# A change to a kernel

A Trainium2 kernel in raw Bass. Each change is traced through the code before it is run; then its result is given, and at the end why.

## The inputs

The reference program's inputs, by name, type and shape:

~~~text
L0_attn_hidden_states: float32 [1, 2048, 1024]
L0_attn_wq: float32 [1024, 1024]
L0_attn_bq: float32 [1024]
L0_attn_wk: float32 [1024, 1024]
L0_attn_bk: float32 [1024]
L0_attn_wv: float32 [1024, 1024]
L0_attn_bv: float32 [1024]
L0_attn_wl: float32 [1024, 1024]
L0_attn_bl: float32 [1024]
L0_ffn_w1: float32 [2752, 1024]
L0_ffn_w2: float32 [2752, 1024]
L0_ffn_w3: float32 [1024, 2752]
~~~

## The kernel

This version passes the check below. Parts that the changes do not touch are left out, as marked.

~~~python
from contextlib import ExitStack
import numpy as np
import concourse.bass as bass
from concourse import mybir
F32 = mybir.dt.float32
F16 = mybir.dt.float16
I32 = mybir.dt.int32
I8 = mybir.dt.int8
ALU = mybir.AluOpType
ACT = mybir.ActivationFunctionType
AX = mybir.AxisListType
ALL_MAX = bass.bass_isa.ReduceOp.max
P = 128
QUAD = 32
BANK = 512
EPS = 1e-5
X_SCALE = 2.0 ** 10
TINY = 2.0 ** -60
EXPONENT_BITS = 0x7F800000
BLOCK = 64
NF4 = np.array([-1.0, -0.6961928009986877, -0.5250730514526367, -0.39491748809814453,
                -0.28444138169288635, -0.18477343022823334, -0.09105003625154495, 0.0,
# ... lines 23 to 25 left out
LEVELS = len(NF4) - 1
BOUNDS = (NF4[:-1] + NF4[1:]) * np.float32(0.5)
def strict_compare(bound):
    b = np.float64(bound)
    middle = (b + np.float64(np.nextafter(bound, np.float32(2.0)))) / 2
    best = None
    for k in range(2000):
        scale = np.float32(1.0 + k * 2.0 ** -23)
        bias = np.float32(np.float64(scale) * middle)
        off = abs(np.float64(bias) / np.float64(scale) - middle)
        if best is None or off < best[0]:
            best = (off, float(scale), -float(bias))
    return best[1], best[2]
COMPARE = [strict_compare(b) for b in BOUNDS]
GRID = 2.0 ** 25
HALF_STEP = [float(np.round((np.float64(NF4[i + 1]) - np.float64(NF4[i])) / 2 * GRID) / GRID)
             for i in range(LEVELS)]
SIGN_RING = 5
class Count:
    def __init__(self, sem):
        self.sem, self.base, self.off = sem, 0, 0
    def at(self, base):
        self.base, self.off = base, 0
    def mark(self, ins):
        self.off += 1
        return ins.then_inc(self.sem, 1)
    def wait(self, eng):
        eng.wait_ge(self.sem, self.base + self.off)
def layer(nc, x, wq, bq, wk, bk, wv, bv, w1, w2, w3, out):
    TOK, E = x.shape[-2:]
    FF = w1.shape[0]
    HD = QUAD
    HEADS = E // HD
    C = E // P
    T = TOK // P
    SB = TOK // BANK
    FT = FF // P
    REST = FF - FT * P
    NB = E // BLOCK
    HALVES = E // BANK
    GROUP = 2
    UNITS = 3 * (FT + 1)
    x_dram = x.rearrange("a s e -> (a s) e")
    x1_dram = nc.dram_tensor("x1", [TOK, E], F32).ap()
    x2_hi_dram = nc.dram_tensor("x2_hi_dram", [TOK, E], F16).ap()
    x2_lo_dram = nc.dram_tensor("x2_lo_dram", [TOK, E], F16).ap()
    with ExitStack() as whole:
        def sem(name):
            return whole.enter_context(nc.semaphore(name))
        def keep(name, shape, dt=F32):
            return whole.enter_context(nc.sbuf_tensor(name, shape, dt))
        bank = whole.enter_context(nc.psum_tensor("bank", [P, 8, BANK], F32))
        ident = keep("ident", [P, P])
        compare_bias = keep("compare_bias", [P, LEVELS])
# ... lines 80 to 84 left out
        inv_pow2 = keep("inv_pow2", [P, 4])
        w_scale = keep("w_scale", [P, 4])
        un_scale = keep("un_scale", [P, 4])
        stats = keep("stats", [P, 2, 6])
        mean_var = keep("mean_var", [P, 2])
        var_eps = keep("var_eps", [P, 1])
        rstd = keep("rstd", [P, 1])
        row_max = keep("row_max", [P, QUAD])
        row_sum = keep("row_sum", [P, QUAD])
        inv_sum = keep("inv_sum", [P, QUAD])
        consts_set = sem("consts_set")
        dve_seq = sem("dve_seq")
        attend_sync, attend_gpsimd, attend_vector, attend_scalar, attend_tensor, ff_raw = attention(nc, locals())
        feed_sync, feed_gpsimd, feed_vector, feed_scalar, feed_tensor = feed_forward(nc, locals())
        def both(attend_program, feed_program, eng):
            feed = feed_program(eng)
            attend_program(eng, feed)
            for _ in feed:
                pass
        with nc.Block() as block:
            @block.sync
            def _(sp):
                both(attend_sync, feed_sync, sp)
            @block.gpsimd
            def _(pool):
                both(attend_gpsimd, feed_gpsimd, pool)
            @block.vector
            def _(dve):
                both(attend_vector, feed_vector, dve)
            @block.scalar
            def _(act):
                both(attend_scalar, feed_scalar, act)
            @block.tensor
            def _(pe):
                both(attend_tensor, feed_tensor, pe)
def attention(nc, g):
    C, T, E, NB, FT, REST, HEADS, HD, HALVES = (g[k] for k in "C T E NB FT REST HEADS HD HALVES".split())
    bank, ident, sem = g["bank"], g["ident"], g["sem"]
    top, top_all, pow2, inv_pow2, w_scale, un_scale = (g[k] for k in "top top_all pow2 inv_pow2 w_scale un_scale".split())
    stats, mean_var, var_eps, rstd = (g[k] for k in "stats mean_var var_eps rstd".split())
    row_max, row_sum, inv_sum, absmax = (g[k] for k in "row_max row_sum inv_sum absmax".split())
    power, compare_bias, consts_set, dve_seq = (g[k] for k in "power compare_bias consts_set dve_seq".split())
    x_dram, x1_dram, x2_hi_dram, x2_lo_dram = (g[k] for k in "x_dram x1_dram x2_hi_dram x2_lo_dram".split())
    w_qkv = [g["wq"], g["wk"], g["wv"]]
    b_qkv = [g["bq"], g["bk"], g["bv"]]
    w1, w2, w3 = g["w1"], g["w2"], g["w3"]
    seq = Count(dve_seq)
    with ExitStack() as mine:
        def sb(name, shape, dt=F32):
            return mine.enter_context(nc.sbuf_tensor(name, shape, dt))
        wT_hi = sb("wT_hi", [P, 3, C, E], F16)
        wT_lo = sb("wT_lo", [P, 3, C, E], F16)
        LOADS = 8
        lo_sums = sb("lo_sums", [P, 3 * C])
        lo_sum = sb("lo_sum", [P, 2])
        with nc.sbuf_tensor("w_raw0", [P, C, E], F32) as w_raw0:
            pass
        bias = sb("bias", [P, 3, E])
        x_nat = sb("x_nat", [P, 2, E])
        x_res = sb("x_res", [P, E])
        xT_hi = sb("xT_hi", [P, 2, C, P], F16)
        xT_lo = sb("xT_lo", [P, 2, C, P], F16)
        TURN = 6
        w_in = [[sem(f"w_in{m}_{k}") for k in range(LOADS)] for m in range(3)]
        w_seen = sem("w_seen")
        lo_looked = sem("lo_looked")
        lo_sum_ready = sem("lo_sum_ready")
        lo_known = sem("lo_known")
        local_max = sem("local_max")
        global_max = sem("global_max")
        scale_set = sem("scale_set")
        w_turned = sem("w_turned")
        w_hi_done = sem("w_hi_done")
        w_lo_done = sem("w_lo_done")
        bias_in = sem("bias_in")
# ... lines 160 to 168 left out
        def load_x(sp, n, slot):
            sp.dma_start(x_nat[:, slot], x_dram[bass.ds(n * P, P), :]).then_inc(x_in[slot], 16)
        def load_res(sp, n):
            sp.dma_start(x_res[:], x_dram[bass.ds(n * P, P), :]).then_inc(res_in, 16)
        def moments(dve, rows, part, mv, ve, ready):
            for h in range(2):
                last = nc.vector.bn_stats(part[:, h], rows[:, h * BANK:(h + 1) * BANK])
            seq.mark(last)
            seq.wait(dve)
            dve.sem_inc(held, 1)
            seq.mark(nc.vector.bn_aggr(mv[:], part[:].rearrange("p h s -> p (h s)")))
            seq.wait(dve)
            nc.vector.tensor_scalar(ve[:], mv[:, 1:2], EPS, None, ALU.add).then_inc(ready, 1)
        def norm_stats(dve, n, slot, loaded):
            dve.wait_ge(x_in[slot], 16 * loaded)
            moments(dve, x_nat[:, slot], stats, mean_var, var_eps, var_ready)
        def inv_std(pool, n):
            pool.wait_ge(var_ready, n + 1)
            nc.gpsimd.tensor_tensor(rstd[:], var_eps[:], power[:, 0:1], ALU.pow).then_inc(rstd_ready, 1)
        def norm_apply(dve, n, slot):
            dve.wait_ge(rstd_ready, n + 1)
            nc.vector.tensor_scalar(x_nat[:, slot], x_nat[:, slot], mean_var[:, 0:1], rstd[:, 0:1],
                                    ALU.subtract, ALU.mult).then_inc(normed, 1)
        def turn(rows, done):
            for h in range(2):
                for c in range(4 * h, 4 * h + 4):
                    last = nc.tensor.transpose(bank[:, TURN + h, (c % 4) * P:(c % 4 + 1) * P], rows[:, c * P:(c + 1) * P], ident[:])
                last.then_inc(done, 1)
        def split_hi(act, n, hi, turned, hi_done):
            for h in range(2):
                act.wait_ge(turned, 2 * n + h + 1)
                nc.scalar.activation(hi[:, 4 * h:4 * h + 4].rearrange("p c s -> p (c s)"), bank[:, TURN + h],
                                     ACT.Copy, scale=X_SCALE).then_inc(hi_done, 1)
        def split_lo(dve, n, lo, hi, hi_done, lo_done):
            for h in range(2):
                dve.wait_ge(hi_done, 2 * n + h + 1)
                nc.vector.scalar_tensor_tensor(lo[:, 4 * h:4 * h + 4].rearrange("p c s -> p (c s)"), bank[:, TURN + h], X_SCALE,
                                               hi[:, 4 * h:4 * h + 4].rearrange("p c s -> p (c s)"),
                                               ALU.mult, ALU.subtract).then_inc(lo_done, 1)
        RING = 4
        FILLS = C * 2
        PART = C // LOADS
        LOOKS = {4 + k: k for k in range(LOADS)}
        SCALE = 13
        STATS, NORM = 4, 8
        with (nc.sbuf_tensor("w_raw1", [P, C, E], F32) as w_raw1, nc.sbuf_tensor("w_raw2", [P, C, E], F32) as w_raw2,
              nc.sbuf_tensor("part_max", [P, 3, LOADS], F32) as part_max,
              nc.sbuf_tensor("lo_abs", [P, E], F16) as lo_abs, nc.Block() as block):
            w_raw = [w_raw0, w_raw1, w_raw2]
            @block.sync
            def _(sp):
                for m in range(3):
                    rows = w_qkv[m].rearrange("(t p) d -> p t d", p=P)
                    for k in range(LOADS):
                        part = slice(k * PART, (k + 1) * PART)
                        sp.dma_start(w_raw[m][:, part], rows[:, part]).then_inc(w_in[m][k], 16)
                sp.wait_ge(w_turned, FILLS)
                load_x(sp, 0, 0)
                load_x(sp, 1, 1)
                for m in range(3):
                    sp.dma_start(bias[:, m], b_qkv[m].rearrange("(o n) -> o n", o=1).to_broadcast([P, E])).then_inc(bias_in, 16)
                load_res(sp, 0)
            @block.gpsimd
            def _(pool):
                pool.memset(ident[:], 0.0).then_inc(consts_set, 1)
                pool.memset(absmax[:], 0.0).then_inc(consts_set, 1)
                pool.memset(power[:, 0:1], -0.5).then_inc(consts_set, 1)
                pool.memset(power[:, 1:2], 0.5).then_inc(consts_set, 1)
                for i in range(LEVELS):
                    pool.memset(compare_bias[:, i:i + 1], COMPARE[i][1]).then_inc(consts_set, 1)
                pool.wait_ge(consts_set, 1)
                pool.affine_select(out=ident[:], in_=ident[:], compare_op=ALU.not_equal, fill=1.0, base=0,
                                   pattern=[[-1, P]], channel_multiplier=1).then_inc(consts_set, 1)
                for m in range(3):
                    pool.wait_ge(local_max, m + 1)
                    nc.gpsimd.partition_all_reduce(top_all[:, m:m + 1], top[:, m:m + 1], P, ALL_MAX).then_inc(global_max, 1)
                inv_std(pool, 0)
                pool.wait_ge(lo_sum_ready, 1)
                nc.gpsimd.partition_all_reduce(lo_sum[:, 1:2], lo_sum[:, 0:1], P, ALL_MAX).then_inc(lo_known, 1)
            @block.vector
            def _(dve):
                def look(m, k):
                    dve.wait_ge(w_in[m][k], 16)
                    nc.vector.tensor_reduce(part_max[:, m, k:k + 1], w_raw[m][:, k * PART:(k + 1) * PART].rearrange("p t d -> p (t d)"),
                                            AX.X, ALU.max, apply_absolute_value=True).then_inc(w_seen, 1)
                    if k == LOADS - 1:
                        dve.wait_ge(w_seen, LOADS * (m + 1))
                        nc.vector.tensor_reduce(top[:, m:m + 1], part_max[:, m], AX.X, ALU.max).then_inc(local_max, 1)
                def find_scale(m):
                    col = slice(m, m + 1)
                    dve.wait_ge(global_max, m + 1)
                    seq.mark(nc.vector.tensor_scalar(pow2[:, col], top_all[:, col], TINY, None, ALU.max))
                    seq.wait(dve)
                    seq.mark(nc.vector.tensor_scalar(pow2[:, col].bitcast(I32), pow2[:, col].bitcast(I32),
                                                     EXPONENT_BITS, None, ALU.bitwise_and))
                    seq.wait(dve)
                    seq.mark(nc.vector.reciprocal(inv_pow2[:, col], pow2[:, col]))
                    seq.mark(nc.vector.tensor_scalar(un_scale[:, col], pow2[:, col], 2.0 ** -14 / X_SCALE, None, ALU.mult))
                    seq.wait(dve)
                    nc.vector.tensor_scalar(w_scale[:, col], inv_pow2[:, col], 2.0 ** 14, None, ALU.mult).then_inc(scale_set, 1)
                for k in range(LOADS):
                    look(0, k)
                find_scale(0)
                for m in range(3):
                    dve.wait_ge(scale_set, m + 1)
                    for f in range(FILLS):
                        n = m * FILLS + f
                        c, half = f // 2, f % 2
                        dst = (slice(None), m, c, slice(half * BANK, half * BANK + BANK))
                        dve.wait_ge(w_hi_done, n + 1)
                        nc.vector.scalar_tensor_tensor(wT_lo[dst], bank[:, n % RING], w_scale[:, m:m + 1], wT_hi[dst],
                                                       ALU.mult, ALU.subtract).then_inc(w_lo_done, 1)
                        if m < 2 and f in LOOKS:
                            look(m + 1, LOOKS[f])
                        elif m < 2 and f == SCALE:
                            find_scale(m + 1)
                        elif m == 2 and f == STATS:
                            norm_stats(dve, 0, 0, 1)
                        elif m == 2 and f == NORM:
                            norm_apply(dve, 0, 0)
                split_lo(dve, 0, xT_lo[:, 0], xT_hi[:, 0], x_hi_done, x_lo_done)
                dve.wait_ge(lo_looked, 3 * C)
                nc.vector.tensor_reduce(lo_sum[:, 0:1], lo_sums[:], AX.X, ALU.max).then_inc(lo_sum_ready, 1)
            @block.scalar
            def _(act):
                def look_at_lo(q):
                    act.wait_ge(w_lo_done, 2 * q + 2)
                    if q > 0:
                        act.wait_ge(lo_looked, q)
                    nc.scalar.activation(lo_abs[:], wT_lo[:, q // C, q % C], ACT.Abs,
                                         accum_out=lo_sums[:, q:q + 1]).then_inc(lo_looked, 1)
                for m in range(3):
                    act.wait_ge(scale_set, m + 1)
                    for f in range(FILLS):
                        n = m * FILLS + f
                        c, half = f // 2, f % 2
                        act.wait_ge(w_turned, n + 1)
                        nc.scalar.activation(wT_hi[:, m, c, half * BANK:half * BANK + BANK], bank[:, n % RING],
                                             ACT.Copy, scale=w_scale[:, m:m + 1]).then_inc(w_hi_done, 1)
                        if half == 1 and n > 1:
                            look_at_lo(n // 2 - 1)
                split_hi(act, 0, xT_hi[:, 0], x_turned, x_hi_done)
                look_at_lo(3 * C - 1)
            @block.tensor
            def _(pe):
                pe.wait_ge(consts_set, 5 + LEVELS)
                for m in range(3):
                    for k in range(LOADS):
                        pe.wait_ge(w_in[m][k], 16)
                    for f in range(FILLS):
                        n = m * FILLS + f
                        c, half = f // 2, f % 2
                        if n >= RING:
                            pe.wait_ge(w_lo_done, n - RING + 1)
                        for j in range(BANK // P):
                            t = half * (BANK // P) + j
                            last = nc.tensor.transpose(bank[:, n % RING, j * P:(j + 1) * P],
                                                       w_raw[m][:, t, c * P:(c + 1) * P], ident[:])
                        last.then_inc(w_turned, 1)
                pe.wait_ge(normed, 1)
                turn(x_nat[:, 0], x_turned)
        x2_hi = sb("x2_hi", [P, C, P], F16)
        x2_lo = sb("x2_lo", [P, C, P], F16)
        qkv = sb("qkv", [P, 3, E])
        qT = sb("qT", [P, QUAD, HEADS])
        kT = sb("kT", [P, QUAD, HEADS])
        vT = sb("vT", [P, QUAD, HD])
        q_diag = sb("q_diag", [P, QUAD, P])
        p_diag = sb("p_diag", [P, QUAD, P])
        probs = sb("probs", [P, QUAD, HEADS])
        flipped = sb("flipped", [P, E])
        ff_raw = sb("ff_raw", [P, E])
        stats2 = sb("stats2", [P, 2, 6])
        mean_var2 = sb("mean_var2", [P, 2])
        var_eps2 = sb("var_eps2", [P, 1])
        rstd2 = sb("rstd2", [P, 1])
        diag_zero = sem("diag_zero")
# ... lines 346 to 348 left out
        q_placed = sem("q_placed")
        k_ready = sem("k_ready")
        v_ready = sem("v_ready")
# ... lines 352 to 360 left out
        x1_out = sem("x1_out")
# ... lines 362 to 367 left out
        x2_out = sem("x2_out")
        ff_in = sem("ff_in")
        absmax_done = sem("absmax_done")
        PROJ_RING = 4
# ... lines 372 to 375 left out
        LOOP = (T - 4) // 2
        MARKS = 7
        def all_steps(eng, step, feed):
            first_steps(step)
            middle_steps(eng, step, feed)
            last_steps(step, feed)
        def first_steps(step):
            step(0, 0, None, attend=False, end=False)
            step(1, 1, None, end=False)
        def middle_steps(eng, step, feed):
            with eng.Fori(0, LOOP) as it:
                for u in range(2):
                    step(it * 2 + 2 + u, u, it)
            step(T - 2, 0, None)
            step(T - 1, 1, None, normalize=False, feed=feed)
        def last_steps(step, feed):
            step(T, 0, None, project=False, normalize=False, feed=feed)
            step(T + 1, 1, None, project=False, normalize=False, attend=False, feed=feed)
        IN_LOOP = (5, 4)
        assert FT == 2 + 3 * LOOP + 1 and REST
        def looks(n, u, it):
            if it is not None:
                places = [u * IN_LOOP[0] + k for k in range(IN_LOOP[u])]
                return [(it * 3 + 2 + q // 3, q % 3, it * 9 + 6 + q, P) for q in places]
            tiles = {0: (0,), 1: (1,), T - 2: (FT - 1, FT)}.get(n, ())
            return [(tile, m, tile * 3 + m, P if tile < FT else REST) for tile in tiles for m in range(3)]
        def sync(sp, feed):
            def load_ff(tile, m, j, rows):
                first = tile * P
                sp.wait_ge(absmax_done, j + 1)
                if m == 2:
                    sp.sem_inc(held, 1)
                if m < 2:
                    sp.dma_start(ff_raw[0:rows], (w1, w2)[m][bass.ds(first, rows), :]).then_inc(ff_in, 16)
                else:
                    sp.dma_start(ff_raw[:, 0:C * rows].rearrange("p (t h) -> p t h", t=C),
                                 w3.rearrange("(t p) h -> p t h", p=P)[:, :, bass.ds(first, rows)]).then_inc(ff_in, 16)
            def step(n, u, it, project=True, normalize=True, attend=True, end=True, feed=None):
                todo = looks(n, u, it)
                if feed and attend and not project:
                    sp.wait_ge(projected, 6 * n)
                    sp.wait_ge(evacuated, 6 * n)
                    next(feed)
                if normalize and not (it is None and n + 2 >= T):
                    sp.wait_ge(x_turned, 2 * n + 2)
                    load_x(sp, n + 2, u)
                for look in todo[:1]:
                    load_ff(*look)
                if end:
                    sp.wait_ge(res_done, n - 1)
                    sp.dma_start(x1_dram[bass.ds((n - 2) * P, P), :], x_res[:]).then_inc(x1_out, 16)
                if feed and not attend:
                    next(feed)
                if feed and project:
                    sp.wait_ge(projected, 6 * n + 2)
# ... lines 431 to 433 left out
                if end and attend:
                    sp.wait_ge(x2_turned, 2 * (n - 1))
                    load_res(sp, n - 1)
                for look in todo[4:]:
                    load_ff(*look)
                if end:
                    sp.wait_ge(x2_lo_done, 2 * n)
                    sp.sem_inc(held, 1)
                    for dram, part in ((x2_hi_dram, x2_hi), (x2_lo_dram, x2_lo)):
                        sp.dma_start(dram[bass.ds((n - 2) * P, P), :], part[:].rearrange("p c s -> p (c s)")).then_inc(x2_out, 16)
                if feed and attend and not project:
                    next(feed)
            sp.sem_inc(x2_out, 32)
            all_steps(sp, step, feed)
            sp.wait_ge(x1_out, 16 * T)
            sp.wait_ge(x2_out, 32 * (T + 1))
        def gpsimd(pool, feed):
            def step(n, u, it, project=True, normalize=True, attend=True, end=True, feed=None):
                if normalize:
                    inv_std(pool, n + 1)
                if end:
                    pool.wait_ge(ctx_ready, n - 1)
                    pool.wait_ge(res_in, 16 * (n - 1))
                    nc.gpsimd.tensor_tensor(x_res[:], x_res[:], flipped[:], ALU.add).then_inc(res_done, 1)
                    pool.wait_ge(var2_ready, n - 1)
                    nc.gpsimd.tensor_tensor(rstd2[:], var_eps2[:], power[:, 0:1], ALU.pow).then_inc(rstd2_ready, 1)
                if feed and attend:
                    next(feed)
# ... lines 462 to 466 left out
        def vector(dve, feed):
            def evacuate(n, u, m, h):
                i = 2 * m + h
                cols = slice(h * BANK, (h + 1) * BANK)
                dve.wait_ge(projected, 6 * n + i + 1)
                nc.vector.scalar_tensor_tensor(qkv[:, m, cols], bank[:, (6 * u + i) % PROJ_RING], un_scale[:, m:m + 1],
                                               bias[:, m, cols], ALU.mult, ALU.add).then_inc(evacuated, 1)
            def look_at(tile, m, j, rows):
                dve.wait_ge(ff_in, 16 * (j + 1))
                if m < 2:
                    part, blocks = slice(0, rows), NB
                else:
                    part, blocks = slice(0, P), C * rows // BLOCK
                if rows == P:
                    to = absmax[:].rearrange("p t m b -> p (t m b)")[:, bass.ds(j * NB, NB)]
                else:
                    to = absmax[part, tile, m, 0:NB] if m < 2 else absmax[:, tile, m, 0::P // rows]
                nc.vector.tensor_reduce(to, ff_raw[part, 0:blocks * BLOCK].rearrange("p (b e) -> p b e", e=BLOCK),
                                        AX.X, ALU.max, apply_absolute_value=True).then_inc(absmax_done, 1)
            def step(n, u, it, project=True, normalize=True, attend=True, end=True, feed=None):
                todo = looks(n, u, it)
                def look():
                    if todo:
                        look_at(*todo.pop(0))
# ... lines 491 to 500 left out
                if attend:
                    evacuate(n - 1, 1 - u, 2, 1)
                    dve.wait_ge(evacuated, 6 * n)
                    nc.vector.transpose(vT[:].rearrange("p t d -> p d t"),
                                        qkv[:, 2].rearrange("p (h d) -> p d h", d=HD)).then_inc(v_ready, 1)
                if normalize:
                    norm_apply(dve, n + 1, 1 - u)
# ... lines 508 to 511 left out
                if feed:
                    if project:
                        dve.wait_ge(absmax_done, 3 * FT + 3 + 1)
                    next(feed)
                if project:
# ... lines 517 to 530 left out
                if end:
                    dve.wait_ge(rstd2_ready, n - 1)
                    dve.wait_ge(x1_out, 16 * (n - 1))
                    nc.vector.tensor_scalar(x_res[:], x_res[:], mean_var2[:, 0:1], rstd2[:, 0:1],
                                            ALU.subtract, ALU.mult).then_inc(normed2, 1)
                if feed and not project:
                    next(feed)
                if attend:
                    dve.wait_ge(exp_done, n)
                    if end:
                        dve.wait_ge(res_done, n - 1)
                    nc.vector.transpose(flipped[:].rearrange("p (t h) -> p t h", h=HEADS), probs[:]).then_inc(p_ready, 1)
                if normalize:
                    split_lo(dve, n + 1, xT_lo[:, 1 - u], xT_hi[:, 1 - u], x_hi_done, x_lo_done)
# ... lines 545 to 550 left out
                if project:
                    dve.wait_ge(evacuated, 6 * n + 2)
                    if not (it is None and n == 0):
                        dve.wait_ge(q_placed, n)
                    nc.vector.transpose(qT[:].rearrange("p t h -> p h t"),
                                        qkv[:, 0].rearrange("p (h d) -> p h d", d=HD)).then_inc(q_ready, 1)
                look()
                if project:
                    evacuate(n, u, 1, 0)
                look()
                if project:
                    evacuate(n, u, 1, 1)
                    dve.wait_ge(evacuated, 6 * n + 4)
                    nc.vector.transpose(kT[:].rearrange("p t h -> p h t"),
                                        qkv[:, 1].rearrange("p (h d) -> p h d", d=HD)).then_inc(k_ready, 1)
                if end:
                    split_lo(dve, n - 2, x2_lo, x2_hi, x2_hi_done, x2_lo_done)
# ... lines 568 to 587 left out
        def scalar(act, feed):
            def place(diag, compact, done):
                for rows in quadrants:
                    last = nc.scalar.activation(diag[rows, :, rows], compact[rows].rearrange("p (t h) -> p t h", h=HEADS), ACT.Copy)
                last.then_inc(done, 1)
            def step(n, u, it, project=True, normalize=True, attend=True, end=True, feed=None):
                if feed and not project:
                    next(feed)
                if attend:
                    act.wait_ge(centered, n)
                    flat = probs[:].rearrange("p t h -> p (t h)")
                    nc.scalar.activation(flat, flat, ACT.Exp, scale=float(1 / np.sqrt(np.float32(HD)))).then_inc(exp_done, 1)
                if feed and attend and not project:
                    next(feed)
# ... lines 602 to 610 left out
                if end:
                    act.wait_ge(x2_out, 32 * (n - 1))
                    split_hi(act, n - 2, x2_hi, x2_turned, x2_hi_done)
                if project:
# ... lines 615 to 621 left out
            all_steps(act, step, feed)
        def tensor(pe, feed):
            def project_one(n, u, it, m, with_lo, between=None):
                for h in range(2):
# ... lines 626 to 645 left out
            def step(n, u, it, project=True, normalize=True, attend=True, end=True, feed=None,
                         with_lo=False):
                def score(first, last):
                    if first == 0:
                        pe.wait_ge(q_placed, n)
                        pe.wait_ge(k_ready, n)
                        if end:
                            pe.wait_ge(ctx_read, n - 1)
                    for t in range(first, last):
                        ins = nc.tensor.matmul(scores[:, t], q_diag[:, t], kT[:, t], start=True, stop=True)
                    if last == QUAD:
                        ins.then_inc(scores_done, 1)
                def mix(first, last):
                    if first == 0:
                        pe.wait_ge(p_placed, n)
                        pe.wait_ge(v_ready, n)
                    for t in range(first, last):
                        ins = nc.tensor.matmul(context[:, t], p_diag[:, t], vT[:, t], start=True, stop=True)
                    if last == QUAD:
                        ins.then_inc(context_done, 1)
# ... lines 666 to 691 left out
                        next(feed)
            def step_with_lo(n, u, it, **parts):
                step(n, u, it, with_lo=True, **parts)
            pe.wait_ge(lo_known, 1)
            has_lo = pe.value_load(lo_sum[0:1, 1:2].bitcast(I32))
            with pe.If(has_lo != 0):
                first_steps(step_with_lo)
                middle_steps(pe, step_with_lo, feed)
            with pe.Else():
                first_steps(step)
                middle_steps(pe, step, feed)
            last_steps(step, feed)
        return sync, gpsimd, vector, scalar, tensor, ff_raw
def feed_forward(nc, g):
    C, T, E, NB, FT, REST, SB, HALVES, GROUP, UNITS = (g[k] for k in "C T E NB FT REST SB HALVES GROUP UNITS".split())
    bank, ident, sem = g["bank"], g["ident"], g["sem"]
    absmax, compare_bias, power = (g[k] for k in "absmax compare_bias power".split())
    top, top_all, pow2, inv_pow2, w_scale, un_scale = (g[k] for k in "top top_all pow2 inv_pow2 w_scale un_scale".split())
    x1_dram, x2_hi_dram, x2_lo_dram, out = (g[k] for k in "x1_dram x2_hi_dram x2_lo_dram out".split())
    w1, w2, w3 = g["w1"], g["w2"], g["w3"]
    out_dram = out.rearrange("a s e -> (a s) e")
    GATE, UP, DOWN, TURN = 0, 2, 4, 6
    ROUNDS = (FT + 1) // GROUP
    ST_BLOCK = BANK // P
    UNIT = ((0, 0), (1, 0), (0, 1), (1, 1), (2, 0), (2, 1), (0, 2), (1, 2), (0, 3))
    AHEAD = 3
    WINDOWS = 6
    STEP_STARTS = (0, 16, 32, 48, 64, 77, 6 * LEVELS)
    with ExitStack() as mine:
        def sb(name, shape, dt=F32):
            return mine.enter_context(nc.sbuf_tensor(name, shape, dt))
        inv_absmax = sb("inv_absmax", [P, FT + 1, 3, NB])
        codes = sb("codes", [P, 2, E])
        w12T_hi = sb("w12T_hi", [P, 2, 2, C, P], F16)
        w12T_lo = sb("w12T_lo", [P, 2, 2, C, P], F16)
        w3T_hi = sb("w3T_hi", [P, 2, E], F16)
# ... lines 728 to 736 left out
        acc = sb("acc", [P, T, E])
# ... lines 738 to 749 left out
        acc_in = sem("acc_in")
# ... lines 751 to 770 left out
        def down_bank(st, h):
            return bank[:, (GATE, UP)[h]] if st % 2 == 0 else bank[:, DOWN + h]
        def rows_of(m, size):
            return (size, E) if m < 2 else (P, C * size)
        def per_block(table, r, v, size):
            m, ahead = UNIT[v]
            rows, cols = rows_of(m, size)
            if size == P:
                part = table[:].rearrange("p t m b -> p (t m b)")[:, bass.ds((r * 2 + ahead) * (3 * NB) + m * NB, NB)]
            else:
                part = table[0:rows, r * 2 + ahead, m, 0:NB] if m < 2 else table[:, r * 2 + ahead, m, 0::P // size]
            return part.unsqueeze(2).to_broadcast([rows, cols // BLOCK, BLOCK])
        def rounds(eng, body):
            with eng.Fori(0, ROUNDS - 2) as r:
                body(r, FULL)
            body(ROUNDS - 2, (P, P, P, REST))
            body(ROUNDS - 1, (P, REST, 0, 0))
        def size_of(v, sizes):
            return sizes[UNIT[v][1]] if v < len(UNIT) else 0
        def steps_of(w, sizes):
            steps = [divmod(at, LEVELS) for at in range(STEP_STARTS[w], STEP_STARTS[w + 1])]
            return [(AHEAD + v, k) for v, k in steps if size_of(AHEAD + v, sizes)]
        FULL = (P, P, P, P)
        first_units = [[(v, k) for k in range(LEVELS)] for v in range(AHEAD)]
        def portion(steps, i, n):
            return steps[i * len(steps) // n:(i + 1) * len(steps) // n]
        def ring(v, k):
            return (LEVELS * v + k) % SIGN_RING
        def split_parts(w12T, w3T, m, par, h, size):
            if m == 1 and size < P:
                return (w12T[:, par, 0, 4 * h:4 * h + 4, size:2 * size],
                        bank[:, TURN + h].rearrange("p (c s) -> p c s", s=P)[:, :, 0:size])
            if m < 2:
                return (w12T[:, par, m, 4 * h:4 * h + 4, 0:size],
                        bank[:, TURN + h].rearrange("p (c s) -> p c s", s=P)[:, :, 0:size])
            return w3T[0:size, par, h * BANK:(h + 1) * BANK], bank[0:size, TURN + h]
        def sync(sp):
            def load(r, v, size):
                m, ahead = UNIT[v]
                rows, cols = rows_of(m, size)
                unit, slot = r * 6 + v, v % 2
                first = (r * 2 + ahead) * P
                if v >= 2:
                    sp.wait_ge(sign_set, (unit - 1) * LEVELS)
                    if m == 2:
                        sp.sem_inc(held, 1)
                if m < 2:
                    sp.dma_start(w_nat[0:rows, slot], (w1, w2)[m][bass.ds(first, rows), :]).then_inc(w_in[slot], 16)
                else:
                    sp.dma_start(w_nat[:, slot, 0:cols].rearrange("p (t h) -> p t h", t=C),
                                 w3.rearrange("(t p) h -> p t h", p=P)[:, :, bass.ds(first, size)]).then_inc(w_in[slot], 16)
            def body(r, sizes):
                for w in range(WINDOWS):
                    v = AHEAD + 1 + w
                    if w + 1 < WINDOWS and size_of(v, sizes):
                        load(r, v, size_of(v, sizes))
                    elif w + 1 == WINDOWS and sizes[3]:
                        load(r + 1, AHEAD, sizes[3])
            def load_tokens(b):
                tiles = slice(b * ST_BLOCK, (b + 1) * ST_BLOCK)
                for part, dram in ((x2T_hi, x2_hi_dram), (x2T_lo, x2_lo_dram)):
                    sp.dma_start(part[:, tiles].rearrange("p t c s -> p t (c s)"),
                                 dram.rearrange("(t p) f -> p t f", p=P)[:, tiles]).then_inc(x2_in[b], 16)
            for v in range(2):
                load(0, v, P)
            yield
            load_tokens(0)
            yield
            load(0, 2, P)
            yield
            load(0, 3, P)
            yield
            for b in range(1, SB):
                load_tokens(b)
            rounds(sp, body)
            for st in range(T):
                sp.wait_ge(down_read[0], (ROUNDS - 1) * T + st + 3)
                sp.wait_ge(summed, (ROUNDS - 1) * T + st + 1 + 2)
                sp.dma_start(out_dram[st * P:(st + 1) * P, :], acc[:, st]).then_inc(stored, 16)
            sp.wait_ge(stored, 16 * T)
        def gpsimd(pool):
            def divide(r, v, size):
                m, _ = UNIT[v]
                rows, cols = rows_of(m, size)
                slot = v % 2
                pool.wait_ge(w_in[slot], (r * 3 + v // 2 + 1) * 16)
                part = w_nat[0:rows, slot, 0:cols].rearrange("p (b e) -> p b e", e=BLOCK)
                nc.gpsimd.tensor_tensor(part, part, per_block(inv_absmax, r, v, size), ALU.mult).then_inc(divided, 1)
            def times_absmax(r, v, size):
                rows, cols = rows_of(UNIT[v][0], size)
                pool.wait_ge(sign_used, (r * 6 + v + 1) * LEVELS + SIGN_RING)
                part = codes[0:rows, v % 2, 0:cols].rearrange("p (b e) -> p b e", e=BLOCK)
                nc.gpsimd.tensor_tensor(part, part, per_block(absmax, r, v, size), ALU.mult).then_inc(rounded, 1)
            def hidden_lo(r, p, sb_, rows):
                tile, par = r * 2 + p, sb_ % 2
                cols = slice(sb_ * BANK, (sb_ + 1) * BANK)
                pool.wait_ge(h_hi_done, tile * SB + sb_ + 1)
                nc.gpsimd.tensor_tensor(hT_lo[0:rows, p, cols], hidden[0:rows, par], hT_hi[0:rows, p, cols],
                                        ALU.subtract).then_inc(h_lo_done[par], 1)
            def add_down(r, st):
                pool.wait_ge(acc_in, 16 * SB)
                pool.wait_ge(down_read[1], r * T + st + 3)
                nc.gpsimd.tensor_tensor(acc[:, st, BANK:], acc[:, st, BANK:], down_part[:, st % 2], ALU.add).then_inc(summed, 1)
            def body(r, sizes):
                for w in range(WINDOWS):
# ... lines 876 to 891 left out
            pool.wait_ge(ff_max, 1)
            nc.gpsimd.partition_all_reduce(top_all[:], top[:], P, ALL_MAX).then_inc(ff_max_all, 1)
            pool.wait_ge(inv_ready, 1)
            divide(0, 0, P)
            pool.wait_ge(ff_floor, 1)
            nc.gpsimd.tensor_tensor(top_all[:, 3:4], pow2[:, 3:4], power[:, 1:2], ALU.pow).then_inc(ff_root, 1)
            divide(0, 1, P)
            yield
# ... lines 900 to 907 left out
        def scalar(act):
            def compare(r, steps, sizes):
                for v, k in steps:
                    size = size_of(v, sizes)
                    rows, cols = rows_of(UNIT[v][0], size)
                    unit = r * 6 + v
                    if k == 0:
                        act.wait_ge(divided, unit + 1)
                    act.wait_ge(sign_used, unit * LEVELS + k + 1)
                    nc.scalar.activation(signs[0:rows, ring(v, k), 0:cols], w_nat[0:rows, v % 2, 0:cols], ACT.Sign,
                                         scale=COMPARE[k][0], bias=compare_bias[0:rows, k:k + 1]).then_inc(sign_set, 1)
            def turned_hi(r, v, size):
                m, ahead = UNIT[v]
                par = ahead % 2
                for h in range(HALVES):
                    act.wait_ge(w_turned, (r * 6 + v) * HALVES + h + 1)
                    dst, src = split_parts(w12T_hi, w3T_hi, m, par, h, size)
                    nc.scalar.activation(dst, src, ACT.Copy).then_inc(w_hi_done, 1)
            def silu(r, p, sb_, rows):
                tile, par = r * 2 + p, sb_ % 2
                act.wait_ge(gate_done, tile * SB + sb_ + 1)
                act.wait_ge(h_lo_done[par], tile * 2 + sb_ // 2 + 1)
                nc.scalar.activation(hidden[0:rows, par], bank[0:rows, GATE + par], ACT.Silu,
                                     scale=un_scale[0:rows, 0:1]).then_inc(silu_done, 1)
            def hidden_hi(r, p, sb_, rows):
                tile, par = r * 2 + p, sb_ % 2
                act.wait_ge(hidden_done[par], tile * 2 + sb_ // 2 + 2)
                nc.scalar.activation(hT_hi[0:rows, p, sb_ * BANK:(sb_ + 1) * BANK], hidden[0:rows, par], ACT.Copy).then_inc(h_hi_done, 1)
            def drain(r, st):
                act.wait_ge(down_done[1], r * T + st + 1)
                act.wait_ge(summed, r * T + st + 1)
                nc.scalar.activation(down_part[:, st % 2], down_bank(st, 1), ACT.Copy,
                                     scale=un_scale[:, 2:3]).then_inc(down_read[1], 1)
# ... lines 941 to 968 left out
            yield
            compare(0, first_units[0][5:7], FULL)
            yield
            compare(0, first_units[0][7:9], FULL)
            yield
            compare(0, first_units[0][9:], FULL)
            compare(0, first_units[1][:8], FULL)
            turned_hi(0, 0, P)
            compare(0, first_units[1][8:], FULL)
            yield
            turned_hi(0, 1, P)
            compare(0, first_units[2], FULL)
            for b in range(SB):
                tiles = slice(b * ST_BLOCK, (b + 1) * ST_BLOCK)
                act.dma_start(acc[:, tiles], x1_dram.rearrange("(t p) e -> p t e", p=P)[:, tiles]).then_inc(acc_in, 16)
            rounds(act, body)
        def vector(dve):
            V = nc.vector
            def sum_steps(r, steps, sizes):
                for v, k in steps:
                    rows, cols = rows_of(UNIT[v][0], size_of(v, sizes))
                    unit = r * 6 + v
                    total = codes[0:rows, v % 2, 0:cols]
                    dve.wait_ge(sign_set, unit * LEVELS + k + 1)
                    part = signs[0:rows, ring(v, k), 0:cols]
                    if k == 0 and v >= 2:
                        dve.wait_ge(w_turned, (unit - 1) * HALVES)
                    for h, (done, credit) in enumerate(((left_sum, 0), (sign_used, SIGN_RING))):
                        half = slice(h * cols // 2, (h + 1) * cols // 2)
# ... lines 998 to 1003 left out
            def turned_lo(r, v, size):
                m, ahead = UNIT[v]
                par = ahead % 2
                for h in range(HALVES):
                    dve.wait_ge(w_hi_done, (r * 6 + v) * HALVES + h + 1)
                    hi, src = split_parts(w12T_hi, w3T_hi, m, par, h, size)
                    lo, _ = split_parts(w12T_lo, w3T_lo, m, par, h, size)
                    V.tensor_tensor(lo, src, hi, ALU.subtract).then_inc(w_lo_done, 1)
            def hidden_value(r, p, sb_, rows):
                tile, par = r * 2 + p, sb_ % 2
                dve.wait_ge(silu_done, tile * SB + sb_ + 1)
                if rows == P:
                    dve.wait_ge(up_done, tile * SB + sb_ + 1)
                up = bank[0:rows, UP + par] if rows == P else bank[rows:2 * rows, GATE + par]
                V.scalar_tensor_tensor(hidden[0:rows, par], up, un_scale[0:rows, 1:2], hidden[0:rows, par],
                                       ALU.mult, ALU.mult).then_inc(hidden_done[par], 1)
            def then(ins):
                seq.mark(ins)
                seq.wait(dve)
            def look_at_scales():
                for m in range(3):
                    then(V.tensor_reduce(top[:, m:m + 1], absmax[:, :, m], AX.XY, ALU.max))
                then(V.tensor_tensor(squares, absmax[:, :, 0:2], absmax[:, :, 0:2], ALU.mult))
                then(V.tensor_reduce(norms, squares, AX.X, ALU.add))
                then(V.tensor_tensor(norm_prod, norms[:, :, 0], norms[:, :, 1], ALU.mult))
                V.tensor_reduce(top[:, 3:4], norm_prod, AX.X, ALU.max).then_inc(ff_max, 1)
            def invert(first, last):
                tiles = slice(first, last)
                V.reciprocal(inv_absmax[:, tiles], inv_absmax[:, tiles]).then_inc(inv_ready, 1)
            def first_reciprocals():
                then(V.tensor_scalar(inv_absmax[:], absmax[:], TINY, None, ALU.max))
                invert(0, 2)
            def floor_scales():
                dve.wait_ge(ff_max_all, 1)
                V.tensor_scalar(pow2[:], top_all[:], TINY, None, ALU.max).then_inc(ff_floor, 1)
            def set_scales():
                dve.wait_ge(ff_root, 1)
                then(V.tensor_copy(pow2[:, 3:4], top_all[:, 3:4]))
                then(V.tensor_scalar(pow2[:].bitcast(I32), pow2[:].bitcast(I32), EXPONENT_BITS, None, ALU.bitwise_and))
                then(V.reciprocal(inv_pow2[:], pow2[:]))
                then(V.tensor_scalar(w_scale[:, 0:3], inv_pow2[:, 0:3], 2.0 ** 14, None, ALU.mult))
                for m in range(3):
                    last = V.tensor_scalar(absmax[:, :, m], absmax[:, :, m], w_scale[:, m:m + 1], None, ALU.mult)
                last.then_inc(scaled, 1)
            def set_un_scales():
                then(V.tensor_scalar(un_scale[:, 0:2], pow2[:, 0:2], 2.0 ** -14 / X_SCALE, None, ALU.mult))
                then(V.tensor_scalar(un_scale[:, 1:2], un_scale[:, 1:2], inv_pow2[:, 3:4], 2.0 ** -2, ALU.mult, ALU.mult))
                then(V.tensor_scalar(un_scale[:, 2:3], pow2[:, 2:3], pow2[:, 3:4], 2.0 ** (2 - 14), ALU.mult, ALU.mult))
            def add_down(r, st):
                dve.wait_ge(acc_in, 16 * SB)
                dve.wait_ge(down_done[0], r * T + st + 1)
                V.scalar_tensor_tensor(acc[:, st, 0:BANK], down_bank(st, 0), un_scale[:, 2:3], acc[:, st, 0:BANK],
                                       ALU.mult, ALU.add).then_inc(down_read[0], 1)
# ... lines 1057 to 1107 left out
            rounds(dve, body)
        def tensor(pe):
            def turn(r, v, size):
                m, _ = UNIT[v]
                unit, slot = r * 6 + v, v % 2
                pe.wait_ge(rounded, unit + 1)
                pe.wait_ge(w_lo_done, unit * HALVES)
                for h in range(HALVES):
                    for c in range(4 * h, 4 * h + 4):
                        if m < 2:
                            last = nc.tensor.transpose(bank[:, TURN + h, c % 4 * P:c % 4 * P + size],
                                                       codes[0:size, slot, c * P:(c + 1) * P], ident[0:size, 0:size])
                        else:
                            last = nc.tensor.transpose(bank[0:size, TURN + h, c % 4 * P:(c % 4 + 1) * P],
                                                       codes[:, slot, c * size:(c + 1) * size], ident[:])
                    last.then_inc(w_turned, 1)
            def gate_up(r, p, sb_, rows):
# ... lines 1125 to 1135 left out
                for m, to, done, outs in products:
                    if sb_ == 0:
                        units = 2 * p + m + 1 if rows == P else 2 * p + 2
                        pe.wait_ge(w_lo_done, (r * 6 + units) * HALVES)
                    dst = bank[0:outs, to + par]
                    for c in range(C):
# ... lines 1142 to 1185 left out
_INS = ["L0_attn_hidden_states", "L0_attn_wq", "L0_attn_bq", "L0_attn_wk", "L0_attn_bk", "L0_attn_wv", "L0_attn_bv",
        "L0_ffn_w1", "L0_ffn_w2", "L0_ffn_w3"]
def kernel(**inputs):
# ... lines 1189 to 1192 left out
    for name in _INS:
        a = np.ascontiguousarray(inputs[name])
        arrays[f"in_{name}"] = a
        args.append(nc.dram_tensor(f"in_{name}", a.shape, mybir.dt.from_np(a.dtype), kind="ExternalInput").ap())
    shape = arrays["in_L0_attn_hidden_states"].shape
    out = nc.dram_tensor("out", shape, F32, kind="ExternalOutput").ap()
# ... lines 1199 to 1202 left out
~~~

## The check

Each version is built for the chip and then run in the instruction-level simulator with its race detector on. The run must end, and the outputs must be finite and agree with the reference within bounds. A version can fail by a data race, a semaphore race, a deadlock, NaN or inf, wrong values, a read of memory that it has not written, or a refusal by the build. The simulator fills memory that was never written with NaN and refuses most reads of bytes that still belong to an earlier tile. The race detector takes semaphore waits and drains, with what follows from them, as order. Queue order serves between TensorE's matmuls and transposes, except in the row-tile case below; on another engine it does not order a compute instruction's write after an earlier compute instruction's read, whatever the distance. It also counts as data races, when nothing orders them, two engines on one PSUM bank and 32-partition quadrant, reads included; two matmuls from different row tiles of one tiling mode into one bank and quadrant; and two Pool instructions in which different Q7 cores both read or both write the same 16 partitions, the cores being counted from each operand's start partition. A wait on an engine's compute instruction covers its earlier compute instructions. Most reads of SBUF or PSUM bytes last written under another tensor's name are refused, padding included.

## Change 1, to the kernel above

~~~diff
--- before.py
+++ after.py
@@ -59,12 +59,12 @@
     C = E // P
     T = TOK // P
     SB = TOK // BANK
+    ST_BLOCK = BANK // P
     FT = FF // P
     REST = FF - FT * P
     NB = E // BLOCK
     HALVES = E // BANK
     GROUP = 2
-    UNITS = 3 * (FT + 1)
     x_dram = x.rearrange("a s e -> (a s) e")
     x1_dram = nc.dram_tensor("x1", [TOK, E], F32).ap()
     x2_hi_dram = nc.dram_tensor("x2_hi_dram", [TOK, E], F16).ap()
@@ -94,7 +94,7 @@
         inv_sum = keep("inv_sum", [P, QUAD])
         consts_set = sem("consts_set")
         dve_seq = sem("dve_seq")
-        attend_sync, attend_gpsimd, attend_vector, attend_scalar, attend_tensor, ff_raw = attention(nc, locals())
+        attend_sync, attend_gpsimd, attend_vector, attend_scalar, attend_tensor, ff_raw, x1_out, x2_out = attention(nc, locals())
         feed_sync, feed_gpsimd, feed_vector, feed_scalar, feed_tensor = feed_forward(nc, locals())
         def both(attend_program, feed_program, eng):
             feed = feed_program(eng)
@@ -118,7 +118,7 @@
             def _(pe):
                 both(attend_tensor, feed_tensor, pe)
 def attention(nc, g):
-    C, T, E, NB, FT, REST, HEADS, HD, HALVES = (g[k] for k in "C T E NB FT REST HEADS HD HALVES".split())
+    C, T, E, NB, FT, REST, HEADS, HD, ST_BLOCK = (g[k] for k in "C T E NB FT REST HEADS HD ST_BLOCK".split())
     bank, ident, sem = g["bank"], g["ident"], g["sem"]
     top, top_all, pow2, inv_pow2, w_scale, un_scale = (g[k] for k in "top top_all pow2 inv_pow2 w_scale un_scale".split())
     stats, mean_var, var_eps, rstd = (g[k] for k in "stats mean_var var_eps rstd".split())
@@ -141,9 +141,9 @@
             pass
         bias = sb("bias", [P, 3, E])
         x_nat = sb("x_nat", [P, 2, E])
-        x_res = sb("x_res", [P, E])
         xT_hi = sb("xT_hi", [P, 2, C, P], F16)
         xT_lo = sb("xT_lo", [P, 2, C, P], F16)
+        qT = sb("qT", [P, QUAD, HEADS])
         TURN = 6
         w_in = [[sem(f"w_in{m}_{k}") for k in range(LOADS)] for m in range(3)]
         w_seen = sem("w_seen")
@@ -227,7 +227,6 @@
                 load_x(sp, 1, 1)
                 for m in range(3):
                     sp.dma_start(bias[:, m], b_qkv[m].rearrange("(o n) -> o n", o=1).to_broadcast([P, E])).then_inc(bias_in, 16)
-                load_res(sp, 0)
             @block.gpsimd
             def _(pool):
                 pool.memset(ident[:], 0.0).then_inc(consts_set, 1)
@@ -327,10 +326,10 @@
                         last.then_inc(w_turned, 1)
                 pe.wait_ge(normed, 1)
                 turn(x_nat[:, 0], x_turned)
+        qkv = sb("qkv", [P, 3, E])
+        x_res = sb("x_res", [P, E])
         x2_hi = sb("x2_hi", [P, C, P], F16)
         x2_lo = sb("x2_lo", [P, C, P], F16)
-        qkv = sb("qkv", [P, 3, E])
-        qT = sb("qT", [P, QUAD, HEADS])
         kT = sb("kT", [P, QUAD, HEADS])
         vT = sb("vT", [P, QUAD, HD])
         q_diag = sb("q_diag", [P, QUAD, P])
@@ -415,6 +414,9 @@
                 if feed and attend and not project:
                     sp.wait_ge(projected, 6 * n)
                     sp.wait_ge(evacuated, 6 * n)
+                    sp.wait_ge(q_placed, n)
+                    sp.wait_ge(v_ready, n)
+                    sp.wait_ge(x2_out, 32 * (T - ST_BLOCK + 1))
                     next(feed)
                 if normalize and not (it is None and n + 2 >= T):
                     sp.wait_ge(x_turned, 2 * n + 2)
@@ -443,6 +445,7 @@
                         sp.dma_start(dram[bass.ds((n - 2) * P, P), :], part[:].rearrange("p c s -> p (c s)")).then_inc(x2_out, 16)
                 if feed and attend and not project:
                     next(feed)
+            load_res(sp, 0)
             sp.sem_inc(x2_out, 32)
             all_steps(sp, step, feed)
             sp.wait_ge(x1_out, 16 * T)
@@ -701,9 +704,9 @@
                 first_steps(step)
                 middle_steps(pe, step, feed)
             last_steps(step, feed)
-        return sync, gpsimd, vector, scalar, tensor, ff_raw
+        return sync, gpsimd, vector, scalar, tensor, ff_raw, x1_out, x2_out
 def feed_forward(nc, g):
-    C, T, E, NB, FT, REST, SB, HALVES, GROUP, UNITS = (g[k] for k in "C T E NB FT REST SB HALVES GROUP UNITS".split())
+    C, T, E, NB, FT, REST, SB, HALVES, GROUP, ST_BLOCK = (g[k] for k in "C T E NB FT REST SB HALVES GROUP ST_BLOCK".split())
     bank, ident, sem = g["bank"], g["ident"], g["sem"]
     absmax, compare_bias, power = (g[k] for k in "absmax compare_bias power".split())
     top, top_all, pow2, inv_pow2, w_scale, un_scale = (g[k] for k in "top top_all pow2 inv_pow2 w_scale un_scale".split())
@@ -712,7 +715,6 @@
     out_dram = out.rearrange("a s e -> (a s) e")
     GATE, UP, DOWN, TURN = 0, 2, 4, 6
     ROUNDS = (FT + 1) // GROUP
-    ST_BLOCK = BANK // P
     UNIT = ((0, 0), (1, 0), (0, 1), (1, 1), (2, 0), (2, 1), (0, 2), (1, 2), (0, 3))
     AHEAD = 3
     WINDOWS = 6
@@ -834,14 +836,14 @@
             for v in range(2):
                 load(0, v, P)
             yield
-            load_tokens(0)
+            for b in range(SB - 1):
+                load_tokens(b)
             yield
             load(0, 2, P)
             yield
             load(0, 3, P)
             yield
-            for b in range(1, SB):
-                load_tokens(b)
+            load_tokens(SB - 1)
             rounds(sp, body)
             for st in range(T):
                 sp.wait_ge(down_read[0], (ROUNDS - 1) * T + st + 3)
@@ -978,6 +980,8 @@
             yield
             turned_hi(0, 1, P)
             compare(0, first_units[2], FULL)
+            act.wait_ge(g["x1_out"], 16 * T)
+            act.wait_ge(g["x2_out"], 32 * (T + 1))
             for b in range(SB):
                 tiles = slice(b * ST_BLOCK, (b + 1) * ST_BLOCK)
                 act.dma_start(acc[:, tiles], x1_dram.rearrange("(t p) e -> p t e", p=P)[:, tiles]).then_inc(acc_in, 16)
~~~

### Trace

1. Hunks in diff order.
- `layer` gains `ST_BLOCK = BANK // P` and loses `UNITS`. The return and unpack add `x1_out` and `x2_out`. `attention` trades `HALVES` for `ST_BLOCK`.
- `x_res` leaves the group after `w_raw0`, and `qT` takes a place there.
- `load_res(sp, 0)` leaves the setup block and becomes the first line of SP's main program.
- After the block, the order becomes `qkv, x_res, x2_hi, x2_lo, kT`.
- SP step T gains waits on `q_placed`, `v_ready` and `x2_out`.
- `load_tokens` for blocks 0 to SB-2 moves into the second feed slice, leaving block SB-1 for the end.
- ScalarE waits for all `x1_out` and `x2_out` before loading `acc`.

2. Names. `g["x1_out"]` and `g["x2_out"]` come from `locals()` of `layer`, read after the unpack, so both exist. `ST_BLOCK` is set before either call and is unpacked by both functions. No printed line uses `UNITS`, or `HALVES` inside `attention`. Omitted lines cannot be checked for them.

3. Sizes. The code implies E = 1024, C = 8, HEADS = 32. `FT == 2 + 3 * LOOP + 1` with T = 16 gives LOOP = 6, FT = 21, SB = 4. `x_res` is 4096 bytes per partition, and `qT` is 32*32*4 = 4096. The group over `w_raw0` was 12+8+4+4+4 = 32 KiB and is again 32 KiB. After it, `x2_hi, x2_lo, qkv, qT, kT` took 2+2+12+4+4 = 24 KiB, and `qkv, x_res, x2_hi, x2_lo, kT` take 12+4+2+2+4 = 24 KiB. `vT` and everything later keep their addresses, and the peak is unchanged.

4. Offsets from attention's base: `wT_hi` and `wT_lo` fill 0..98304. `lo_sums` and `lo_sum` end near 98408. Then `bias` runs to 110720, `x_nat` to 118912, `xT_hi` to 123008, `xT_lo` to 127104, `qT` to 131200, `qkv` to 143488, `x_res` to 147584, and `x2_hi`/`x2_lo` to 151680.

5. Does the moved `load_res(sp, 0)` hit live `w_raw1` bytes? `x_res` now covers 12 to 16 KiB of `w_raw1`. Inside the block SP waits only for `w_turned >= FILLS` = 16, the m = 0 turns, so that wait alone would not free `w_raw1`. The load is now issued by `sync`, in the outer Block after the setup Block closes. By then PE has issued its last transposes of `w_raw1`, and the join of all engines at a Block's end must order them. The nested layout rests on that join, but the printed lines do not show it and the Trainium skill does not say. The `w_raw1` loads themselves were waited for by PE and DVE. This stays the first residual risk.

6. First use of `x_res`: Pool at n = 2 waits `res_in >= 16`, which `load_res(sp, 0)` meets. `load_res(sp, n - 1)` at n = 2 waits `x2_turned >= 2`. The numbering of `res_in` is unchanged. `qT` is first written by DVE's transpose at n = 0, before any `place`, under its own name.

7. SP feed slices. `next(feed)` at T-1 issues the `w_nat` loads. At the start of step T it issues tokens 0..2, at that step's end `load(0, 2)`, and at T+1 `load(0, 3)`. What follows the last yield runs in the draining `for`, since a `next` that exhausted the generator would raise StopIteration. `load_tokens(3)` therefore follows SP's `x2_out >= 32 * 17`.

8. Is the DRAM source ready? Blocks 0..2 are tiles 0..11. The wait is 32*(16-4+1) = 416: 32 initial plus 12 tiles at 32. Tiles 12 and 13 are also issued by then, so could their early increments stand in for an older tile? The DMA page warns of exactly that for two DMAs sharing a semaphore. At n = 15 ScalarE waits `x2_out >= 32*14` = 448 before `split_hi`. DVE's `split_lo` follows it, and SP waits `x2_lo_done` before storing tile 13. The chain is the same at each n, so a tile's stores start only after every earlier tile's full count. Tiles 0..12 have landed before SP enters step 16. The value is already 448, and only tile 13's increments are in flight. No substitution is possible.

9. Destinations of the early tokens. Lines 728 to 736, which hold `x2T_hi` and `x2T_lo`, are left out, so their start S is unknown. Blocks 0..2 cover S..S+24K and S+32K..S+56K. With the visible sizes and plausible `w_nat`, `signs`, `hT`, `hidden` and `down_part` before them, S is near 80000. The second range then ends near 137344, inside `qkv`, short of `x_res` at 143488.

10. Releases in that range. `projected >= 96` covers `wT`, `xT` and PE's reads of `x_nat`. `evacuated >= 96` covers `bias` and DVE's earlier work. `q_placed >= 16` covers ScalarE's reads of `qT`. `v_ready >= 16` marks the transpose from `qkv[:, 2]`; the q and k transposes of tile 15 are earlier on DVE, and a wait on an engine's compute instruction covers its earlier compute instructions. The old `x_res` at 118912 would have been in the way while live, and it has moved beyond.

11. Can the new waits deadlock? `v_ready` 16 comes right behind DVE's `evacuate(15, ..., 2, 1)`, the 96th evacuation, which SP already awaited. Between them there is only `dve.wait_ge(evacuated, 96)`. `q_placed` 16 must come before PE's step-16 `score`, hence before ScalarE's exp of that step. Nothing printed makes it depend on SP's step 16. 416 is already met.

12. ScalarE's `acc` loads. `x1_out` totals 16 stores * 16 = 16*T, and `x2_out` totals 32*(T+1). Both waits sit after the last yield, hence after ScalarE's own `split_hi` of tile 15, so SP can reach both totals. They cover `x_res` and `x2_hi`/`x2_lo`, whose new addresses fall where `acc` may lie. They also order the `x1_dram` reads.

13. `load_tokens(3)` may cover the tail of `qkv` and part of `x_res`. The last `x2_out` stores follow `x2_lo_done`, hence the turn that read `x_res`, and SP also waited for every `x1_out`. Each block has its own `x2_in[b]`, so issuing blocks 1 and 2 early does not mix counts.

14. Weighing. No fault is certain on the printed lines. The riskiest new access is the early DMA into `x2T_lo` over `qT` and `qkv`, closed by `sp.wait_ge(q_placed, n)` and `sp.wait_ge(v_ready, n)`. Next is `load_res(sp, 0)` over `w_raw1`, resting on the join of the setup Block. If something does break, a data race at an unseen offset is likeliest. The forecast is a pass.

Verdict before the run: it passes the check (chance of passing: 84 in 100).

### Result

The version passed the check.

## Why change 1 passed

A near version failed with a data race:

~~~text
RaceCondition: Single-core race (core 0)
WRITE(acc) without proper synchronization with prior op READ(x2_hi) that updates x2_out to 528, but this WRITE only waited on x2_out >= 512. Both are SDMA packets (numbered per (queue, engine) ring, over the whole run, in the order their producers registered them): prior is packets on HWDGE queue of SP (qSPDynamicHW) engines 0,1,2,3,4,5,6,7,8,9,10,11,12,13,14,15 (#181 on engine 0); current is packets on HWDGE queue of Activation (qActDynamicHW) engines 0,1,2,3,4,5,6,7,8,9,10,11,12,13,14,15 (#0 on engine 0): different DMA queues, and nothing but a waited semaphore orders packets across queues.  [cut]
[cut]
~~~

From that version to this one:

~~~diff
--- before.py
+++ after.py
@@ -95,5 +95,5 @@
         consts_set = sem("consts_set")
         dve_seq = sem("dve_seq")
-        attend_sync, attend_gpsimd, attend_vector, attend_scalar, attend_tensor, ff_raw = attention(nc, locals())
+        attend_sync, attend_gpsimd, attend_vector, attend_scalar, attend_tensor, ff_raw, x1_out, x2_out = attention(nc, locals())
         feed_sync, feed_gpsimd, feed_vector, feed_scalar, feed_tensor = feed_forward(nc, locals())
         def both(attend_program, feed_program, eng):
@@ -705,5 +705,5 @@
                 middle_steps(pe, step, feed)
             last_steps(step, feed)
-        return sync, gpsimd, vector, scalar, tensor, ff_raw
+        return sync, gpsimd, vector, scalar, tensor, ff_raw, x1_out, x2_out
 def feed_forward(nc, g):
     C, T, E, NB, FT, REST, SB, HALVES, GROUP, ST_BLOCK = (g[k] for k in "C T E NB FT REST SB HALVES GROUP ST_BLOCK".split())
@@ -981,4 +981,6 @@
             turned_hi(0, 1, P)
             compare(0, first_units[2], FULL)
+            act.wait_ge(g["x1_out"], 16 * T)
+            act.wait_ge(g["x2_out"], 32 * (T + 1))
             for b in range(SB):
                 tiles = slice(b * ST_BLOCK, (b + 1) * ST_BLOCK)
~~~

The place that could break most easily is ScalarE's load of `acc` from `x1_dram`. The change moves `x2_hi` and `x2_lo` behind `qkv` and `x_res`, and the near version's message shows a write of `acc` meeting bytes that SP's store of `x2_hi` reads.

T is 16. `sp.sem_inc(x2_out, 32)` plus two stores of 16 for each of 16 tiles gives 544. In step T + 1 ScalarE waits `act.wait_ge(x2_out, 32 * (n - 1))`, which is 512: tiles 0 to 14. The last tile's `x2_hi` store moves the count to 528, exactly the message's pair. That store runs on SP's queue and the `acc` load on ScalarE's, and per the message only a waited semaphore orders packets across queues. The Trainium skill's DMA page likewise takes the full completion count as the order.

The added `act.wait_ge(g["x2_out"], 32 * (T + 1))` waits for 544, so both last stores have landed. The return and unpack lines carry the semaphore there. The `x1_out` wait of 256 adds little: DVE already waits for 16 * 16 at n = 17 before its last `x_res` normalization, on which ScalarE's last `split_hi` depends through the PE turn.

On a chip. No chip run of this version is shown, and a pass in the simulator leaves that open.

The trace in hindsight. The forecast was right. Step 12 decided it: both totals are awaited, and the waits "cover `x_res` and `x2_hi`/`x2_lo`, whose new addresses fall where `acc` may lie". The near run confirms that overlap for `x2_hi`. Step 14 ranked the early token load and `load_res(sp, 0)` higher; neither raced in the passing run, so the doubt of step 5 about the setup Block's join is settled for the checker only. Steps 9 and 13 rest on a guessed start near 80000, since the declarations of the token tiles are left out; step 7's first feed slice and step 11's `q_placed` chain also touch left-out lines.

To carry over. When a buffer moves and a DMA on another queue later fills a tensor over its bytes, compare the last count that the issuing engine waited for with the final count of the stores that read the buffer, the initial increment included.
